# A change to a kernel

A Trainium2 kernel in Tile. Each change is traced through the code before it is run; then its result is given, and at the end why.

## The reference

~~~python
import numpy as np
import jax
import jax.numpy as jnp
def _softmax(x, axis=-1):
    return jax.nn.softmax(x, axis=axis)
def _gelu(x):
    return jax.nn.gelu(x, approximate=True)
def _silu(x):
    return jax.nn.silu(x)
def _sigmoid(x):
    return jax.nn.sigmoid(x)
def _layernorm(x, axis=-1, eps=1e-05):
    m = jnp.mean(x, axis=axis, keepdims=True)
    v = jnp.var(x, axis=axis, keepdims=True)
    return (x - m) / jnp.sqrt(v + eps)
def _scatter_add(tgt, idx, src, axis=0):
    return tgt.at[idx].add(src)
def _segment_sum(src, seg, n):
    return jax.ops.segment_sum(src, seg, n)
kernel_name = 'mk_adaln_ffn_d1_seqx_r2_f89b1b'
def setup_inputs(seed: int=0):
    np.random.seed(seed)
    _w = jnp.asarray
    def _rec_inputs():
        import jax
        import jax.numpy as jnp
        _rk = jax.random.key(seed)
        x = -7.109e-05 + 0.9999 * jax.random.normal(jax.random.fold_in(_rk, 1), (8, 1024, 512), jnp.float32)
        _lenS = 1024 - jax.random.randint(jax.random.fold_in(_rk, 7), (8,), 0, max(1, 1024 // 4) + 1, jnp.int32)
        _lenS2 = 1024 - jax.random.randint(jax.random.fold_in(_rk, 8), (8,), 0, max(1, 1024 // 4) + 1, jnp.int32)
        cond_512 = 0.0061147 + 1.02565 * jax.random.normal(jax.random.fold_in(_rk, 11), (8, 256), jnp.float32)
        return (x, cond_512)
    x, cond_512 = _rec_inputs()
    def _L0_cond_setup():
        import jax, jax.numpy as jnp
        import numpy as np
        W_DIM = 256
        CLAMP = 256.0
        key = jax.random.key(seed)
        ks = jax.random.split(key, 6)
        B, L, C = (8, 4096, 512)
        return {'x': jax.random.normal(ks[0], (B, L, C), dtype=jnp.float32), 'w': jax.random.normal(ks[1], (B, W_DIM), dtype=jnp.float32), 'weight': jax.random.normal(ks[2], (C, C), dtype=jnp.float32), 'bias': jax.random.normal(ks[3], (C,), dtype=jnp.float32), 'affine_w': jax.random.normal(ks[4], (C, W_DIM), dtype=jnp.float32), 'affine_b': jnp.ones((C,), dtype=jnp.float32)}
    _L0_cond_all = _L0_cond_setup()
    _L0_cond_in = {k: v for k, v in _L0_cond_all.items() if k in ('weight', 'bias', 'affine_w', 'affine_b')}
    del _L0_cond_all
    def _L0_ffn_setup():
        import jax, jax.numpy as jnp
        import numpy as np
        B, T, C = (1, 2048, 512)
        E, K = (64, 8)
        G, TG = (8, 4)
        H, HS = (256, 1024)
        STD = 0.02
        def _route(xf, router_w, e_bias):
            S = xf.shape[0]
            scores = jax.nn.sigmoid(xf @ router_w.T)
            sb = scores + e_bias
            epg = E // G
            grp = jax.lax.top_k(sb.reshape(S, G, epg), K // TG)[0].sum(-1)
            gidx = jax.lax.top_k(grp, TG)[1]
            gmask = jnp.zeros((S, G), bool).at[jnp.arange(S)[:, None], gidx].set(True)
            emask = jnp.repeat(gmask, epg, axis=1)
            masked = jnp.where(emask, sb, -jnp.inf)
            topk_idx = jax.lax.top_k(masked, K)[1]
            w = jnp.take_along_axis(scores, topk_idx, axis=1)
            w = w / (w.sum(-1, keepdims=True) + 1e-20)
            return (topk_idx, w)
        key = jax.random.key(seed)
        ks = jax.random.split(key, 9)
        return {'x': jax.random.normal(ks[0], (B, T, C), jnp.float32), 'router_w': jax.random.normal(ks[1], (E, C), jnp.float32) * C ** (-0.5), 'e_bias': jnp.zeros((E,), jnp.float32), 'gate_w': jax.random.normal(ks[2], (E, C, H), jnp.float32) * STD, 'up_w': jax.random.normal(ks[3], (E, C, H), jnp.float32) * STD, 'down_w': jax.random.normal(ks[4], (E, H, C), jnp.float32) * STD, 'sh_gate_w': jax.random.normal(ks[5], (C, HS), jnp.float32) * STD, 'sh_up_w': jax.random.normal(ks[6], (C, HS), jnp.float32) * STD, 'sh_down_w': jax.random.normal(ks[7], (HS, C), jnp.float32) * STD}
    _L0_ffn_all = _L0_ffn_setup()
    _L0_ffn_in = {k: v for k, v in _L0_ffn_all.items() if k in ('router_w', 'e_bias', 'gate_w', 'up_w', 'down_w', 'sh_gate_w', 'sh_up_w', 'sh_down_w')}
    del _L0_ffn_all
    return {'x': x, 'cond_512': cond_512, 'L0_cond_weight': _L0_cond_in['weight'], 'L0_cond_bias': _L0_cond_in['bias'], 'L0_cond_affine_w': _L0_cond_in['affine_w'], 'L0_cond_affine_b': _L0_cond_in['affine_b'], 'L0_ffn_router_w': _L0_ffn_in['router_w'], 'L0_ffn_e_bias': _L0_ffn_in['e_bias'], 'L0_ffn_gate_w': _L0_ffn_in['gate_w'], 'L0_ffn_up_w': _L0_ffn_in['up_w'], 'L0_ffn_down_w': _L0_ffn_in['down_w'], 'L0_ffn_sh_gate_w': _L0_ffn_in['sh_gate_w'], 'L0_ffn_sh_up_w': _L0_ffn_in['sh_up_w'], 'L0_ffn_sh_down_w': _L0_ffn_in['sh_down_w']}
def reference(x, cond_512, L0_cond_weight, L0_cond_bias, L0_cond_affine_w, L0_cond_affine_b, L0_ffn_router_w, L0_ffn_e_bias, L0_ffn_gate_w, L0_ffn_up_w, L0_ffn_down_w, L0_ffn_sh_gate_w, L0_ffn_sh_up_w, L0_ffn_sh_down_w):
    import jax
    import jax.numpy as jnp
    def _L0_cond_ref(x, w, weight, bias, affine_w, affine_b):
        import jax, jax.numpy as jnp
        import numpy as np
        W_DIM = 256
        CLAMP = 256.0
        B, L, C = x.shape
        gain = 1.0 / np.sqrt(W_DIM).astype(np.float32)
        styles = w @ (affine_w * gain).T + affine_b
        ws = weight[None, :, :] * styles[:, None, :]
        dcoefs = jax.lax.rsqrt(jnp.sum(ws * ws, axis=2) + 1e-08)
        xm = x * styles[:, None, :]
        y = jnp.einsum('blc,oc->blo', xm, weight)
        y = y * dcoefs[:, None, :]
        y = jnp.clip(y + bias, -CLAMP, CLAMP)
        return y
    def _L0_ffn_ref(x, router_w, e_bias, gate_w, up_w, down_w, sh_gate_w, sh_up_w, sh_down_w):
        import jax, jax.numpy as jnp
        import numpy as np
        B, T, C = (1, 2048, 512)
        E, K = (64, 8)
        G, TG = (8, 4)
        H, HS = (256, 1024)
        STD = 0.02
        def _route(xf, router_w, e_bias):
            S = xf.shape[0]
            scores = jax.nn.sigmoid(xf @ router_w.T)
            sb = scores + e_bias
            epg = E // G
            grp = jax.lax.top_k(sb.reshape(S, G, epg), K // TG)[0].sum(-1)
            gidx = jax.lax.top_k(grp, TG)[1]
            gmask = jnp.zeros((S, G), bool).at[jnp.arange(S)[:, None], gidx].set(True)
            emask = jnp.repeat(gmask, epg, axis=1)
            masked = jnp.where(emask, sb, -jnp.inf)
            topk_idx = jax.lax.top_k(masked, K)[1]
            w = jnp.take_along_axis(scores, topk_idx, axis=1)
            w = w / (w.sum(-1, keepdims=True) + 1e-20)
            return (topk_idx, w)
        Bq, Tq, Cq = x.shape
        xf = x.reshape(Bq * Tq, Cq)
        shared = jax.nn.silu(xf @ sh_gate_w) * (xf @ sh_up_w) @ sh_down_w
        topk_idx, w = _route(xf, router_w, e_bias)
        fe = topk_idx.reshape(-1)
        order = jnp.argsort(fe, stable=True)
        tok = order // K
        sorted_x = xf[tok]
        group_sizes = jnp.bincount(fe, length=E).astype(jnp.int32)
        g = jax.lax.ragged_dot(sorted_x, gate_w, group_sizes)
        u = jax.lax.ragged_dot(sorted_x, up_w, group_sizes)
        h = jax.nn.silu(g) * u
        o = jax.lax.ragged_dot(h, down_w, group_sizes)
        o = o * w.reshape(-1)[order][:, None]
        routed = jnp.zeros_like(xf).at[tok].add(o)
        return (shared + routed).reshape(Bq, Tq, Cq)
    x = x + _L0_ffn_ref(_L0_cond_ref(x, cond_512, L0_cond_weight, L0_cond_bias, L0_cond_affine_w, L0_cond_affine_b), L0_ffn_router_w, L0_ffn_e_bias, L0_ffn_gate_w, L0_ffn_up_w, L0_ffn_down_w, L0_ffn_sh_gate_w, L0_ffn_sh_up_w, L0_ffn_sh_down_w)
    return x
_drawn_inputs = setup_inputs
def setup_inputs(seed=0):
    import zlib
    import numpy as np
    out = dict(_drawn_inputs(seed))
    spreads = {'L0_cond_affine_b': (1.0, 0.6), 'L0_ffn_e_bias': (0.0, 1.361)}
    factors = {'L0_ffn_router_w': 3.278}
    for name, (base, spread) in spreads.items():
        noise = np.random.default_rng([zlib.crc32(name.encode()), seed]).standard_normal(out[name].shape)
        drawn = base * np.exp(spread * noise) if base else spread * noise
        out[name] = jnp.asarray(drawn.astype(out[name].dtype))
    for name, factor in factors.items():
        out[name] = (out[name] * factor).astype(out[name].dtype)
    return out
~~~

## The kernel

This version passes the check below. Parts that the changes do not touch are left out, as marked.

~~~python
from contextlib import ExitStack
import numpy as np
import concourse.bacc as bacc
import concourse.bass as bass
import concourse.tile as tile
from concourse import mybir
from concourse._compat import with_exitstack
from concourse.bass_utils import run_bass_kernel_spmd
F32 = mybir.dt.float32
F32R = mybir.dt.float32r
I32 = mybir.dt.int32
AF = mybir.ActivationFunctionType
# ... lines 13 to 15 left out
PSUM = bass.MemoryType.PSUM
IOA = bass.IndirectOffsetOnAxis
P = 128
B, L, C = 8, 1024, 512
N = B * L
WD = 256
E, K, H, HS = 64, 8, 256, 1024
G, EPG, TG = 8, 8, 4
TT = 512
NT = N // TT
# ... lines 26 to 51 stand in the diff
    nc = tc.nc
    V, S, PE, GP, SP = nc.vector, nc.scalar, nc.tensor, nc.gpsimd, nc.sync
    def sub(o, a, b):
        V.tensor_tensor(o, a, b, ALU.subtract)
    def split(hi, lo, src):
        S.copy(hi, src)
        sub(lo, src, hi.bitcast(F32))
    y_d = nc.dram_tensor("y_d", [N + NTRASH, C], F32).ap()
    yT_d = nc.dram_tensor("yT_d", [NT, P, KC * TT], F32).ap()
    tab_d = nc.dram_tensor("tab_d", [P * NSB, 2], I32).ap()
    pp = ctx.enter_context(tc.tile_pool(name="pp", bufs=1, reuse_waits="tile"))
    cs = pp.tile([P, C_END], F32, name="cs")
    ident = cs[:, C_ID:C_ID + P]
    ones = cs[:, C_ONE:C_ONE + P]
    idr = pp.tile([P, P], F32R, name="idr")
    tokw = pp.tile([P, NSB, 2], I32, name="tokw")
    iexp = pp.tile([1, NE], I32, name="iexp")
# ... lines 69 to 75 stand in the diff
    hp = dctx.enter_context(tc.tile_pool(name="hp", bufs=2, reuse_waits="tile"))
    psg = dctx.enter_context(tc.tile_pool(name="psg", bufs=3, space=PSUM, reuse_waits="tile"))
    score = rp.tile([P, NB, E], F32, name="score")
    mask = rp.tile([P, E, NB], F32, name="mask")
    ebb = rp.tile([P, E], F32, name="ebb")
# ... lines 81 to 83 left out
    def gate_up(j, c):
        yh, yl = ys[j]
        pr = []
        for q in range(2):
            p_ = psg.tile([P, TT], F32, name="gu")
            n = 0
            for k in range(KC):
                for w_, y_ in ((guh[c], yh), (guh[c], yl), (gul[c], yh)):
                    PE.matmul(p_, lhsT=w_[:, q * KC + k], rhs=y_[k], start=n == 0, stop=n == 3 * KC - 1)
                    n += 1
            pr.append(p_)
        hb[j, c] = pr
    def hidden(j, c):
        pr = hb[j, c]
        h = hp.tile([P, TT], F32, name="h", bufs=1)
        hh = hp.tile([P, TT], F32R, name="hh")
        hl = hp.tile([P, TT], F32R, name="hl")
        S.activation(h, pr[0], AF.Silu)
        V.tensor_tensor(h, h, pr[1], ALU.mult)
# ... lines 103 to 131 left out
        V.tensor_reduce(m1, s4, axis=AX.X, op=ALU.max)
        yield 1.3
        V.tensor_tensor(e4, s4, m1.unsqueeze(2).to_broadcast([P, NG, EPG]), ALU.is_equal)
        V.tensor_reduce(cn, e4, axis=AX.X, op=ALU.add)
        yield 1.3
        V.scalar_tensor_tensor(e4, e4, -BIG, s4, ALU.mult, ALU.add)
        V.tensor_reduce(m2, e4, axis=AX.X, op=ALU.max)
# ... lines 139 to 166 left out
    with ExitStack() as actx:
        wa = actx.enter_context(tc.tile_pool(name="wa", bufs=1, reuse_waits="tile"))
        xa = actx.enter_context(tc.tile_pool(name="xa", bufs=2, reuse_waits="tile"))
        psa = actx.enter_context(tc.tile_pool(name="psa", bufs=1, space=PSUM, reuse_waits="tile"))
# ... lines 171 to 178 left out
        wv = wT.rearrange("(k p) o -> k p o", p=P)
# ... lines 180 to 199 left out
        def styles():
            ps0 = []
            for m in range(KC):
                tag = "py" if m < KC - 1 else "psm"
                ps0.append(psa.tile([P, B], F32, name="ps0", tag=tag, bufs=3 if m < KC - 1 else 1))
# ... lines 205 to 242 left out
            h = xa.tile([P, TT], F32R, name="xh", bufs=6)
            l = xa.tile([P, TT], F32R, name="xl", bufs=6)
# ... lines 245 to 249 left out
        def cond(j, m, each=lambda k: None):
# ... lines 251 to 254 left out
            yh.append(yp.tile([P, TT], F32R, name="yh"))
            yl.append(yp.tile([P, TT], F32R, name="yl"))
            py = psa.tile([P, TT], F32, name="py", bufs=3)
# ... lines 258 to 289 left out
        def rows(j, m):
# ... lines 291 to 310 left out
        with tc.manual_schedule(engines={ET.PE, ET.Activation, ET.DVE}):
            styles()
            for j in range(NT):
# ... lines 314 to 318 left out
                for m in range(KC):
                    if j == 0 and m == 0:
                        cond(0, 0, demod_sum)
                        cond(0, 1)
                        demodulation()
                    elif j or m > 1:
                        cond(j, m)
# ... lines 326 to 334 left out
                if j == 0:
                    V.tensor_copy(idr, ident)
                    split(rhl[:, :, 0], rhl[:, :, 1], rr)
                if j in GUA:
                    load_gu(GUA.index(j))
            cond_lo(NT - 1, KC - 1)
            ys[NT - 1] = st[NT - 1][1:]
            gate_up(NT - 1, 0)
            scores(NT - 2)
# ... lines 344 to 497 stand in the diff
        psb = bctx.enter_context(tc.tile_pool(name="psb", bufs=1, space=PSUM, reuse_waits="tile"))
        sbt = rctx.enter_context(tc.tile_pool(name="sbt", bufs=1, side="right", reuse_waits="tile"))
        psr = rctx.enter_context(tc.tile_pool(name="psr", bufs=1, space=PSUM, side="right", reuse_waits="tile"))
        dnh, dnl = {}, {}
        def fetch_dn(hc):
            gur["d", hc] = xb.tile([P, C], F32, name="dnr", tag="gur")
            SP.dma_start(gur["d", hc], shdn[hc * P:(hc + 1) * P])
        def load_dn(hc):
            raw = gur.pop(("d", hc))
            dnh[hc] = pools["swb"].tile([P, C], F32R, name=f"dnh{hc}")
            dnl[hc] = pools["swb"].tile([P, C], F32R, name=f"dnl{hc}")
            split(dnh[hc], dnl[hc], raw)
        def route_slots():
            for c in range(NB // NBC):
                for cost in route_mask(c):
                    yield cost
            rt = sbt.tile([P, E], F32, name="rt")
            for a in range(0, E, 16):
# ... lines 516 to 595 stand in the diff
            for i, a in enumerate(range(0, E, 8)):
                sc = rp.tile([P, 8, NB], F32, name="sc", tag="sb")
                scf = sc.rearrange("p e b -> p (e b)")
                mk = mask[:, a:a + 8]
                V.tensor_tensor_scan(scf, ones[:, 0:1].to_broadcast([P, 8 * NB]), mk.rearrange("p e b -> p (e b)"), last, ALU.mult, ALU.add)
                V.tensor_copy(car[:, i:i + 1], scf[:, 8 * NB - 1:])
                last = car[:, i:i + 1]
# ... lines 603 to 613 stand in the diff
                bl = slice(c * 8, (c + 1) * 8)
                mv = mask[:, :, bl].rearrange("p e b -> p b e")
                p8 = sbt.tile([P, 8, 8], F32, name="p8")
                for b in range(8):
                    V.max(p8[:, b], mv[:, b])
                yield 1.1
                w8 = sbt.tile([P, 8, 8], F32, name="w8")
                for k in range(K):
                    q = rp.tile([P, 8, E], F32, name="q", tag="e1")
                    V.tensor_tensor(q, mv, p8[:, :, k:k + 1].to_broadcast([P, 8, E]), ALU.is_equal)
                    V.tensor_tensor(q, q, score[:, bl], ALU.mult)
                    V.tensor_reduce(w8[:, :, k:k + 1], q, axis=AX.X, op=ALU.add)
                    yield 1.9
                ws = sbt.tile([P, 8], F32, name="ws")
                V.tensor_reduce(ws, w8, axis=AX.X, op=ALU.add)
                V.tensor_scalar(ws, ws, 1.0e-20, None, ALU.add)
                V.reciprocal(ws, ws)
                tw = twa[:, c]
                V.tensor_tensor(tw[:, :, :, 1].bitcast(F32), w8, ws.unsqueeze(2).to_broadcast([P, 8, 8]), ALU.mult)
                GP.iota(tw[:, :, :, 0], pattern=[[P, 8], [0, 8]], base=c * 8 * P, channel_multiplier=1)
                V.tensor_scalar(p8, p8, -1.0, None, ALU.add)
                si = sbt.tile([P, 8, 8], I32, name="si")
                lo = sbt.tile([P, 8, 8], I32, name="lo")
                yield 1.7
                rr_ = sbt.tile([P, 8, 8], F32, name="rr_")
                r1 = sbt.tile([P, 8, 8], F32, name="r1")
                r2 = sbt.tile([P, 8, 8], F32, name="r2")
# ... lines 641 to 647 stand in the diff
                    V.tensor_scalar(o_, rr_, gp[:, b:b + 1], gs[:, b:b + 1], ALU.is_ge, ALU.mult)
                    if b < TBITS - 1:
                        V.tensor_tensor(r1, r1, r2, ALU.max)
                V.tensor_scalar(si, si, 7, None, ALU.logical_shift_right)
                V.tensor_tensor(si, si, r1, ALU.add)
                V.scalar_tensor_tensor(ad, lo, float(NSB), si, ALU.mult, ALU.add)
                yield 1.8
                for b in range(8):
                    for k in range(K):
                        i_ = GP.indirect_dma_start(tab_d, IOA(ad[:, b, k:k + 1], 0), tw[:, b, k], None)
                        i_ = getattr(i_, "ins", i_)
                        if c or b or k:
                            tc.declare_no_dep(i_, group="slots", reason="each slot is written once")
                        tc.add_to_no_dep_group("slots", i_)
                    yield 0
# ... lines 663 to 669 stand in the diff
        def fetch_y(j, k):
            gur["y", j, k] = xb.tile([P, TT], F32, name="yr", tag="gur")
            SP.dma_start(gur["y", j, k], yT_d[j, :, k * TT:(k + 1) * TT])
        def load_y(j, k):
            yh, yl = ys.setdefault(j, ([], []))
            yh.append(yp.tile([P, TT], F32R, name="yh"))
            yl.append(yp.tile([P, TT], F32R, name="yl"))
            split(yh[k], yl[k], gur.pop(("y", j, k)))
        acc = {}
        def down(j, c):
            hh, hl = hb.pop((j, c))
            if c == 0:
                acc[j] = [psb.tile([P, C], F32, name=f"po{s}") for s in range(4)]
            for s in range(4):
                ts = slice(s * P, (s + 1) * P)
                for n, (h_, w_) in enumerate(((hh, dnh), (hh, dnl), (hl, dnh))):
                    PE.matmul(acc[j][s], lhsT=h_[:, ts], rhs=w_[c], start=c == 0 and n == 0, stop=c == HC - 1 and n == 2)
        xn = {}
        def fetch_res(j):
            for s in range(4):
                r = j * TT + s * P
                xn[s] = xb.tile([P, C], F32, name="xn", bufs=4)
                SP.dma_start(xn[s], x[r:r + P])
        def finish(j):
            for s in range(4):
                r = j * TT + s * P
                V.tensor_tensor(xn[s], xn[s], acc[j][s], ALU.add)
                SP.dma_start(out[r:r + P], xn[s])
            del acc[j]
        with tc.manual_schedule(engines={ET.PE, ET.SP, ET.Activation, ET.DVE}):
            order = [NT - 1] + list(range(NT - 1))
            steps = [(j, c) for j in order for c in range(HC)]
            todo = []
            def fetch(f, g, *a):
                f(*a)
                todo.append((g, a))
            fetch(fetch_dn, load_dn, 0)
            for i, (j, c) in enumerate(steps):
                nxt = steps[i + HC][0] if i + HC < len(steps) else None
                if i:
                    gate_up(j, c)
                now, todo[:] = todo[:], []
                if c == HC - 1:
                    for g, a in now:
# ... lines 714 to 716 left out
                if c < HC - 1:
                    for g, a in now:
                        g(*a)
                if i == len(steps) - 3:
                    assert next(rgen, None) is None
                    rctx.close()
                    c0 = cctx.enter_context(tc.tile_pool(name="c0", bufs=1, side="right", reuse_waits="tile"))
                    psc0 = cctx.enter_context(tc.tile_pool(name="psc0", bufs=1, space=PSUM, side="right", reuse_waits="tile"))
                    allot(c0, kinds, FIRST)
                    allot(psc0, pkinds, dict(pt=1))
# ... lines 727 to 735 stand in the diff
                        finish(steps[i - 1][0])
                if i + 1 < HC:
                    fetch(fetch_dn, load_dn, i + 1)
                if i + len(GUA) < HC:
                    fetch(lambda hc: fetch_gu(hc, xb, 2), load_gu, i + len(GUA))
                if nxt is not None and c >= 4:
                    for k in ((0,), (1,), (2, 3), ())[c - 4]:
                        fetch(fetch_y, load_y, nxt, k)
# ... lines 744 to 752 stand in the diff
    dctx.close()
    with cctx:
        allot(cctx.enter_context(tc.tile_pool(name="cp", bufs=1, reuse_waits="tile")), kinds, None)
        allot(cctx.enter_context(tc.tile_pool(name="psc", bufs=1, space=PSUM, reuse_waits="tile")), pkinds, None)
# ... lines 757 to 772 stand in the diff
)
def _layout(i):
    f = {k: np.asarray(v) for k, v in i.items()}
    a = {}
    x2 = f["x"].reshape(N, C)
# ... lines 778 to 781 left out
    a["vecs"] = np.stack([f["L0_cond_bias"].reshape(KC, P).T, f["L0_cond_affine_b"].reshape(KC, P).T], 1)
# ... lines 783 to 785 left out
    gu_ = lambda w: w.reshape(E, KC, 4, 32, H).transpose(0, 1, 3, 2, 4).reshape(E, P, KC * H)
    dn_ = f["L0_ffn_down_w"].reshape(E, 2, P, C).transpose(0, 2, 1, 3).reshape(E, P, 2 * C)
    a["wexp"] = np.concatenate([gu_(f["L0_ffn_gate_w"]), gu_(f["L0_ffn_up_w"]), dn_], 2)
    gu = np.stack([f["L0_ffn_sh_gate_w"], f["L0_ffn_sh_up_w"]], 0)
# ... lines 790 to 792 left out
    return {k: np.ascontiguousarray(v) for k, v in a.items()}
def kernel(**inputs):
# ... lines 795 to 797 left out
    for name, shape in _SHAPES.items():
        assert arrays[name].shape == shape, (name, arrays[name].shape)
        args.append(nc.dram_tensor(f"in_{name}", shape, F32, kind="ExternalInput").ap())
# ... lines 801 to 805 left out
~~~

## The check

Each version is built for the chip and then run in the instruction-level simulator with its race detector on. The run must end, and the outputs must be finite and agree with the reference within bounds. A version can fail by a data race, a semaphore race, a deadlock, NaN or inf, wrong values, a read of memory that it has not written, or a refusal by the build. The simulator fills memory that was never written with NaN and refuses most reads of bytes that still belong to an earlier tile. Tile gives a tile its slot at its first write; tiles of one tag take their slots in the order in which the code first writes them, while other ready work may be reordered; a deadlock over slots is found when the kernel is built.

## Change 1, to the kernel above

~~~diff
--- before.py
+++ after.py
@@ -26,26 +26,28 @@
 NB = N // P
 KC = C // P
 HC = HS // P
-IT = 256
-NU = N * K // IT
-NX = E // 2
-NSB = (NU + NX) * 2
+QT = 512
+NU = N * K // QT
+NX = E // 4
+NSB = (NU + NX) * 4
 NH = E
-NF = NU - NH // 2
-NE = NH + NF + NX
-NTRASH = 2 * P
-TBITS = 5
+NP = E
+NF = NU - NH // 4 - NP // 2
+NE = NH + NP + NF + NX
+NTRASH = 4 * P
+TBITS = 4
 GROUPS = [(b, 1 << b) for b in range(TBITS - 1, -1, -1)] + [(TBITS, 1)]
 BIG = 1.0e30
 C_ID, C_TRI, C_CUM, C_ONE, C_IOTA = 0, 128, 256, 320, 448
-C_END = C_IOTA + NH + NF + 16
+C_GRP = C_IOTA + NH + NP + NF
+C_END = C_GRP + 8
 def _consts():
     c = np.zeros((P, C_END), np.float32)
     c[:, C_ID:C_ID + P] = np.eye(P)
     c[:, C_TRI:C_TRI + P] = np.triu(np.ones((P, P)), 1)
     c[:E, C_CUM:C_CUM + E] = np.triu(np.ones((E, E)))
     c[:, C_ONE:C_ONE + P] = 1.0
-    c[:, C_IOTA:C_END] = np.concatenate([np.arange(NH), NH + 2 * np.arange(NF), 2 * np.arange(16)])[None, :]
+    c[:, C_IOTA:C_END] = np.concatenate([np.arange(NH), NH + 2 * np.arange(NP), NH + 2 * NP + 4 * np.arange(NF), 4 * np.arange(8)])[None, :]
     return c
 @with_exitstack
 def body(ctx, tc, xT, x, condT, wT, vecs, affT, rwT, ebias, wexp, shgu, shdn, cst, out):
@@ -69,7 +71,7 @@
     tbit = pp.tile([P, 8], I32, name="tbit")
     dctx = ExitStack()
     rctx, cctx = ExitStack(), ExitStack()
-    FIRST = dict(xgm=6, wgm=2, wdm=3, dh=1, dl=1, gh=1, gl=1, xh=1, xl=1)
+    FIRST = dict(xg=2, wg=2, wd=3, gh=1, gl=1, xh=1, xl=1)
     sw = rctx.enter_context(tc.tile_pool(name="sw", bufs=1, side="right", reuse_waits="tile"))
     rp = rctx.enter_context(tc.tile_pool(name="rp", bufs=1, side="right", reuse_waits="tile"))
     yp = dctx.enter_context(tc.tile_pool(name="yp", bufs=6, reuse_waits="tile"))
@@ -344,154 +346,202 @@
             hidden(NT - 1, 0)
             logits(NT - 1)
             scores(NT - 1)
-    wg = {"main": [None] * 2, "tail": [None] * 2}
-    wd = {"main": [None] * 3, "tail": [None] * 3}
-    xg = {"main": [None] * 6, "tail": [None] * 4}
-    gh, gl, xh, xl, dh, dl, hh, hl = ([None] * 3 for _ in range(8))
-    pt, pg, pu, po, hf = ([None] * 2 for _ in range(5))
-    oc = [None] * 4
+    wg, xg, gh, gl, xh, xl, dh, dl, hh, hl, hf, oc, pt, po = ([None] * 2 for _ in range(14))
+    pg = [None] * 4
+    wd = [None] * 3
     kinds = [
-        (wg["main"], [P, 2048], F32, "wgm"), (wd["main"], [P, 1024], F32, "wdm"), (xg["main"], [P, C], F32R, "xgm"),
-        (gh, [P, 2048], F32R, "gh"), (gl, [P, 2048], F32R, "gl"), (xh, [P, KC, IT], F32R, "xh"), (xl, [P, KC, IT], F32R, "xl"),
-        (dh, [P, 1024], F32R, "dh"), (dl, [P, 1024], F32R, "dl"), (hh, [P, 2, IT], F32R, "hh"), (hl, [P, 2, IT], F32R, "hl"),
-        (hf, [P, 2, IT], F32, "hf"), (oc, [P, C], F32, "oc"),
-        (wg["tail"], [P, 2048], F32, "wgt"), (wd["tail"], [P, 1024], F32, "wdt"), (xg["tail"], [P, C], F32R, "xgt"),
+        (wg, [P, 2048], F32, "wg"), (wd, [P, 1024], F32, "wd"), (xg, [P, 4, C], F32R, "xg"),
+        (gh, [P, 2048], F32R, "gh"), (gl, [P, 2048], F32R, "gl"), (xh, [P, KC, QT], F32R, "xh"), (xl, [P, KC, QT], F32R, "xl"),
+        (dh, [P, 1024], F32R, "dh"), (dl, [P, 1024], F32R, "dl"), (hh, [P, 2, QT], F32R, "hh"), (hl, [P, 2, QT], F32R, "hl"),
+        (hf, [P, QT], F32, "hf"), (oc, [P, 4, C], F32, "oc"),
     ]
-    pkinds = [
-        (pt, [P, KC, P], F32R, "pt"), (pg, [P, 2, IT], F32, "pg"), (pu, [P, 2, IT], F32, "pu"), (po, [P, C], F32, "po"),
-    ]
+    pkinds = [(pt, [P, KC, P], F32R, "pt"), (pg, [P, QT], F32, "pg"), (po, [P, C], F32, "po")]
     def allot(pool, kinds, most):
         for lst, shape, dt, name in kinds:
             for q in range(min(len(lst), most.get(name, len(lst)) if most else len(lst))):
                 if lst[q] is None and (not most or name in most):
                     lst[q] = pool.tile(shape, dt, name=f"{name}{q}")
     held = {}
+    bank = [0]
+    turn = {"now": [], "before": []}
+    def behind():
+        turn["before"], turn["now"] = turn["now"] or turn["before"], []
+    def queued(i_):
+        i_ = getattr(i_, "ins", i_)
+        for p in turn["before"]:
+            tc.add_manual_dep(i_, p.name, mybir.DependencyInfo(mybir.DependencyClass.NoSync, mybir.DependencyReason.DATA), reason="the order of GpSimd's transfers")
+        turn["now"].append(i_)
+        return i_
+    def next_pg():
+        bank[0] += 1
+        return pg[bank[0] % 4]
     class Unit:
-        def __init__(self, unit, block, nb, rings, seq, turn, a, b):
-            self.unit, self.block, self.nb, self.t = unit, block, nb, rings
-            self.seq, self.turn, self.a, self.b = seq, turn, a, b
-            self.q = seq % 2
-            self.loaded, self.ready = "", False
-        def x(self, s):
-            r = xg[self.t]
-            return r[(2 * self.turn + s) % len(r)]
-    def load(u, when=None, parts="gdx"):
-        u.loaded += parts
+        def __init__(self, unit, block, nb, i):
+            self.unit, self.block, self.nb, self.q, self.d = unit, block, nb, i % 2, i % 3
+            self.loaded, self.ready = False, False
+    def load(u, when=None):
+        u.loaded = True
         e = SP.value_load(iexp[0:1, u.unit:u.unit + 1], min_val=0, max_val=E - 1)
-        for a, ws in enumerate((wg[u.t], wd[u.t])):
-            if "gd"[a] not in parts:
-                continue
-            q = u.turn % len(ws)
-            src = wexp[bass.ds(e, 1), :, 2048 * a:2048 + 1024 * a].rearrange("a p f -> p (a f)")
-            c, had = when, held.pop((u.t, a, q), None)
+        for name, q, dst, lo, n in (("g", u.q, wg[u.q], 0, 2048), ("d", u.d, wd[u.d], 2048, 1024)):
+            src = wexp[bass.ds(e, 1), :, lo:lo + n].rearrange("a p f -> p (a f)")
+            c, had = when, held.pop((name, q), None)
             if when is None:
                 c = None if had is None else e != had
-                held[u.t, a, q] = e
+                held[name, q] = e
             if c is None:
-                SP.dma_start(ws[q], src)
+                SP.dma_start(dst, src)
             else:
-                SP.dma_start(ws[q], src, cond=c)
-        for s in range(u.nb if "x" in parts else 0):
-            GP.indirect_dma_start(u.x(s).bitcast(F32), None, y_d, IOA(tokw[:, u.block + s, 0:1], 0))
-    def prep_x(u, s, p_):
+                SP.dma_start(dst, src, cond=c)
+        behind()
+        for s in range(u.nb):
+            queued(GP.indirect_dma_start(xg[u.q][:, s].bitcast(F32), None, y_d, IOA(tokw[:, u.block + s, 0:1], 0)))
+    def turn_x(u, s):
         for k in range(KC):
-            PE.transpose(p_[:, k], u.x(s)[:, k * P:(k + 1) * P], idr)
+            PE.transpose(pt[s % 2][:, k], xg[u.q][:, s, k * P:(k + 1) * P], idr)
+    def prep_x(u, s):
+        p_ = pt[s % 2]
         sl = slice(s * P, (s + 1) * P)
-        S.copy(xh[u.a][:, :, sl], p_.bitcast(F32))
-        sub(xl[u.a][:, :, sl], p_.bitcast(F32), xh[u.a][:, :, sl].bitcast(F32))
-    def prep_w(u):
-        w_, h_, l_ = wg[u.t][u.turn % 2], gh[u.a], gl[u.a]
-        for c in range(0, 2048, 1024):
-            split(h_[:, c:c + 1024], l_[:, c:c + 1024], w_[:, c:c + 1024])
-    def gate_up_c(u, between):
-        h, g_, u_ = hf[u.q], pg[u.q], pu[u.q]
-        if u.nb == 1:
-            n = 0
-            for k in range(KC):
-                for x_, w_ in ((xh, gh), (xl, gh), (xh, gl)):
-                    wv = w_[u.a].rearrange("p (o k h) -> p k o h", o=2, k=KC)
-                    PE.matmul(g_, lhsT=x_[u.a][:, k, :P], rhs=wv[:, k], start=n == 0, stop=n == 3 * KC - 1)
-                    n += 1
-                if k == 1:
-                    between()
-            split(dh[u.b], dl[u.b], wd[u.t][u.turn % 3])
-            S.activation(h[:, 0], g_[:, 0], AF.Silu)
-            V.tensor_tensor(h[:, 0], h[:, 0], g_[:, 1], ALU.mult)
-            return
-        for o, p_ in ((0, g_), (1024, u_)):
+        S.copy(xh[u.q][:, :, sl], p_.bitcast(F32))
+        sub(xl[u.q][:, :, sl], p_.bitcast(F32), xh[u.q][:, :, sl].bitcast(F32))
+    def prep_w(u, c):
+        sl = slice(c * 1024, (c + 1) * 1024)
+        split(gh[u.q][:, sl], gl[u.q][:, sl], wg[u.q][:, sl])
+    def prep_d(u):
+        split(dh[u.q], dl[u.q], wd[u.d])
+    def part(u, o, m, out):
+        n, w = 0, u.nb * P
+        for k in range(KC):
+            c = 1024 * o + k * H + m * P
+            for w_, x_ in ((gh, xh), (gh, xl), (gl, xh)):
+                PE.matmul(out, lhsT=w_[u.q][:, c:c + P], rhs=x_[u.q][:, k, :w], start=n == 0, stop=n == 3 * KC - 1)
+                n += 1
+    def half(u, i, out):
+        n = 0
+        for k in (0, 1) if i == 0 else (2, 3):
+            for x_, w_ in ((xh, gh), (xl, gh), (xh, gl)):
+                wv = w_[u.q].rearrange("p (o k h) -> p k o h", o=2, k=KC)
+                PE.matmul(out.rearrange("p (o h) -> p o h", o=2), lhsT=x_[u.q][:, k, :P], rhs=wv[:, k], start=n == 0 and i == 0, stop=n == 5 and i == 1)
+                n += 1
+    def gate_up_c(u):
+        if u.nb == 4:
             for m in range(2):
-                n = 0
-                for k in range(KC):
-                    c = o + k * H + m * P
-                    for w_, x_ in ((gh, xh), (gh, xl), (gl, xh)):
-                        PE.matmul(p_[:, m], lhsT=w_[u.a][:, c:c + P], rhs=x_[u.a][:, k], start=n == 0, stop=n == 3 * KC - 1)
-                        n += 1
-            if o == 0:
-                between()
-        split(dh[u.b], dl[u.b], wd[u.t][u.turn % 3])
-        S.activation(h, g_, AF.Silu)
-        V.tensor_tensor(h, h, u_, ALU.mult)
-        split(hh[u.b], hl[u.b], h)
+                g_, u_ = next_pg(), next_pg()
+                h = hf[m]
+                part(u, 0, m, g_)
+                yield None
+                part(u, 1, m, u_)
+                def first(g_=g_, u_=u_, h=h):
+                    S.activation(h, g_, AF.Silu)
+                    V.tensor_tensor(h, h, u_, ALU.mult)
+                def second(h=h, m=m):
+                    split(hh[u.q][:, m], hl[u.q][:, m], h)
+                yield first, second
+        elif u.nb == 2:
+            g_, u_ = next_pg(), next_pg()
+            h = hf[u.q]
+            for o, p_ in ((0, g_), (1, u_)):
+                for m in range(2):
+                    part(u, o, m, p_[:, m * 256:(m + 1) * 256])
+                    if o == 0 and m == 1:
+                        yield lambda: S.activation(h, g_, AF.Silu), lambda: None
+                    elif m == 0:
+                        yield None
+            def second():
+                o_ = [a[u.q][:, :, :256] for a in (hh, hl)]
+                split(*o_, h.rearrange("p (m s) -> p m s", m=2))
+            yield lambda: V.tensor_tensor(h, h, u_, ALU.mult), second
+        else:
+            p_ = next_pg()
+            h = hf[u.q]
+            half(u, 0, p_)
+            yield None
+            half(u, 1, p_)
+            def first():
+                S.activation(h[:, :256], p_[:, :256], AF.Silu)
+                V.tensor_tensor(h[:, :256], h[:, :256], p_[:, 256:], ALU.mult)
+            yield first, lambda: None
     def turn_h(u):
-        h, p_ = hf[u.q], pu[u.q]
+        p_ = next_pg()
         for m in range(2):
-            PE.transpose(p_[:, m, :P], h[:, 0, m * P:(m + 1) * P], ident)
-        split(hh[u.b][:, :, :P], hl[u.b][:, :, :P], p_[:, :, :P])
+            PE.transpose(p_[:, m * P:(m + 1) * P], hf[u.q][:, m * P:(m + 1) * P], ident)
+        split(hh[u.q][:, :, :P], hl[u.q][:, :, :P], p_[:, :2 * P].rearrange("p (m s) -> p m s", m=2))
     def down_c(u):
-        prev = None
+        prev = []
+        behind()
         for s in range(u.nb):
-            p_ = po[(u.seq + s) % 2]
+            p_ = po[s % 2]
             n = 0
             for k in range(2):
                 for h_, w_ in ((hh, dh), (hh, dl), (hl, dh)):
-                    PE.matmul(p_, lhsT=h_[u.b][:, k, s * P:(s + 1) * P], rhs=w_[u.b][:, k * C:(k + 1) * C], start=n == 0, stop=n == 5)
+                    PE.matmul(p_, lhsT=h_[u.q][:, k, s * P:(s + 1) * P], rhs=w_[u.q][:, k * C:(k + 1) * C], start=n == 0, stop=n == 5)
                     n += 1
-            ob = oc[(2 * u.seq + s) % 4]
-            wgt = tokw[:, u.block + s, 1:2].bitcast(F32)
-            S.mul(ob, p_, wgt)
-            i_ = GP.indirect_dma_start(out, IOA(tokw[:, u.block + s, 0:1], 0), ob, None, compute_op=ALU.add)
-            i_ = getattr(i_, "ins", i_)
-            if s:
-                tc.declare_no_dep(i_, prev, reason="an item's rows differ")
-            prev = i_
+            S.mul(oc[u.q][:, s], p_, tokw[:, u.block + s, 1:2].bitcast(F32))
+            i_ = queued(GP.indirect_dma_start(out, IOA(tokw[:, u.block + s, 0:1], 0), oc[u.q][:, s], None, compute_op=ALU.add))
+            for p in prev:
+                tc.declare_no_dep(i_, p, reason="a unit's rows differ")
+            prev.append(i_)
     def step(j, units):
         last = units[j - 1] if j >= 1 else None
-        def between():
-            if last is not None and last.nb == 1:
+        cur = units[j] if 0 <= j < len(units) else None
+        nxt = units[j + 1] if 0 <= j + 1 < len(units) else None
+        for u in units[max(j + 1, 0):j + 3]:
+            if not u.loaded:
+                load(u)
+        todo = []
+        if nxt is not None and not nxt.ready:
+            todo = list(range(nxt.nb))
+        turned = last is None or last.nb > 1
+        turns, w = len(todo), 0
+        def turn_more(n):
+            got = [todo.pop(0) for _ in range(min(n, len(todo)))]
+            for s in got:
+                turn_x(nxt, s)
+            return got
+        ask = 1 if cur is None or cur.nb > 1 else 2
+        for i, after in enumerate(gate_up_c(cur) if cur is not None else ()):
+            got = turn_more(ask)
+            if not turned:
                 turn_h(last)
-        for u in units[max(j + 1, 0):j + 3]:
-            rest = "".join(q for q in "gdx" if q not in u.loaded)
-            if rest:
-                load(u, None, rest)
-        if 0 <= j + 1 < len(units) and not units[j + 1].ready:
-            for s in range(units[j + 1].nb):
-                prep_x(units[j + 1], s, pt[(units[j + 1].seq + s) % 2])
-            prep_w(units[j + 1])
-        if 0 <= j < len(units):
-            gate_up_c(units[j], between)
-        else:
-            between()
+                turned = True
+            if after is None:
+                for s in got:
+                    prep_x(nxt, s)
+                if i == 2:
+                    prep_d(cur)
+                continue
+            after[0]()
+            for s in got:
+                prep_x(nxt, s)
+            after[1]()
+            if cur.nb == 1:
+                prep_d(cur)
+            if nxt is not None and not nxt.ready:
+                for c in range(w, w + 1 if cur.nb > 1 else 2):
+                    prep_w(nxt, c)
+                w += 1
+        while todo:
+            for s in turn_more(2):
+                prep_x(nxt, s)
+        if cur is None and nxt is not None and not nxt.ready:
+            for c in range(2):
+                prep_w(nxt, c)
+        if not turned:
+            turn_h(last)
         if last is not None:
             down_c(last)
-    units, nh, nf = [], 0, 0
-    for i in range(NH + NF):
-        if i % 9 in (6, 8):
-            units.append(Unit(nh, nh, 1, "tail", i, nh, i % 3, i % 3))
-            nh += 1
-        else:
-            units.append(Unit(NH + nf, NH + 2 * nf, 2, "main", i, nf, i % 3, i % 3))
-            nf += 1
-    groups, r, turn = {}, 0, 0
-    for n, (b, size) in enumerate(GROUPS):
-        j = 9 * (9 + 4 * n) + 2
-        fa = [q for q in range(3) if q != (j + 1) % 3]
-        fb = [q for q in range(3) if q != j % 3]
-        groups[j] = (b, [
-            Unit(NH + NF + r + q, 2 * (NU + r + q), 2, "tail", j + 1 + q, turn + q, fa[q % 2], fb[q % 2])
-            for q in range(size)
-        ])
+    units, count = [], [0, 0, 0]
+    for i in range(NH + NP + NF):
+        kind = (0, 2, 1, 2, 0, 2, 1, 2, 0, 1, 2, 0, 1)[i % 13]
+        n = count[kind]
+        count[kind] += 1
+        units.append((
+            lambda: Unit(n, n, 1, i), lambda: Unit(NH + n, NH + 2 * n, 2, i), lambda: Unit(NH + NP + n, NH + 2 * NP + 4 * n, 4, i),
+        )[kind]())
+    assert count == [NH, NP, NF]
+    groups, r = [], 0
+    for b, size in GROUPS:
+        groups.append((b, [Unit(NH + NP + NF + r + q, 4 * (NU + r + q), 4, q) for q in range(size)]))
         r += size
-        turn += size
     with ExitStack() as bctx:
         pools["swb"] = bctx.enter_context(tc.tile_pool(name="swb", bufs=1, reuse_waits="tile"))
         xb = bctx.enter_context(tc.tile_pool(name="xb", bufs=2, reuse_waits="tile"))
@@ -516,80 +566,92 @@
                 V.tensor_reduce(rt[:, a:a + 16], mask[:, a:a + 16], axis=AX.X, op=ALU.add)
                 yield 1.1
             ps = psr.tile([P, 512], F32, name="ps")
-            ecnt = sbt.tile([E, 8], F32, name="ecnt")
+            ecnt = sbt.tile([E, 12], F32, name="ecnt")
             eci = sbt.tile([E, 4], I32, name="eci")
             PE.matmul(ps[:E, 0:1], lhsT=rt, rhs=ones[:, 0:1], start=True, stop=True)
             V.tensor_scalar(ecnt[:, 0:1], ps[:E, 0:1], float(P - 1), None, ALU.add)
             V.tensor_copy(eci[:, 0:1], ecnt[:, 0:1])
             V.tensor_scalar(eci[:, 0:1], eci[:, 0:1], 7, None, ALU.logical_shift_right)
-            V.tensor_scalar(eci[:, 1:2], eci[:, 0:1], 1, None, ALU.logical_shift_right)
-            V.tensor_scalar(eci[:, 2:3], eci[:, 0:1], 1, None, ALU.bitwise_and)
-            V.tensor_copy(ecnt[:, 1:3], eci[:, 1:3])
-            yield 1.5
-            PE.matmul(ps[:E, 1:3], lhsT=cs[:E, C_CUM:C_CUM + E], rhs=ecnt[:, 1:3], start=True, stop=True)
-            PE.matmul(ps[:, 3:5], lhsT=ones[:E], rhs=ecnt[:, 1:3], start=True, stop=True)
-            V.tensor_copy(ecnt[:, 3:5], ps[:E, 1:3])
-            ti = sbt.tile([P, 4], I32, name="ti")
+            V.tensor_scalar(eci[:, 1:2], eci[:, 0:1], 2, None, ALU.logical_shift_right)
+            V.tensor_scalar(eci[:, 2:3], eci[:, 0:1], 1, 1, ALU.logical_shift_right, ALU.bitwise_and)
+            V.tensor_scalar(eci[:, 3:4], eci[:, 0:1], 1, None, ALU.bitwise_and)
+            V.tensor_copy(ecnt[:, 1:4], eci[:, 1:4])
+            yield 1.7
+            PE.matmul(ps[:E, 1:4], lhsT=cs[:E, C_CUM:C_CUM + E], rhs=ecnt[:, 1:4], start=True, stop=True)
+            PE.matmul(ps[:, 4:7], lhsT=ones[:E], rhs=ecnt[:, 1:4], start=True, stop=True)
+            ti = sbt.tile([P, 8], I32, name="ti")
             tf = sbt.tile([P, 4], F32, name="tf")
             tb = sbt.tile([P, 2, 8], I32, name="tb")
             gp = sbt.tile([P, 8], F32, name="gp")
             gs = sbt.tile([P, 8], F32, name="gs")
-            V.tensor_scalar(ti[:, 0:1], ps[:, 4:5], 1.0, None, ALU.add)
+            V.tensor_scalar(ti[:, 0:1], ps[:, 6:7], 1.0, None, ALU.add)
             V.tensor_scalar(ti[:, 1:2], ti[:, 0:1], 1, None, ALU.logical_shift_right)
             V.tensor_copy(tf[:, 0:1], ti[:, 1:2])
-            V.tensor_scalar(ti[:, 2:3], ps[:, 3:4], tf[:, 0:1], float(-NU), ALU.add, ALU.add)
-            V.tensor_scalar(tbit[:, TBITS:TBITS + 1], ti[:, 2:3], TBITS, None, ALU.logical_shift_right)
-            V.tensor_tensor(ti[:, 3:4], ti[:, 2:3], tbit[:, TBITS:TBITS + 1], ALU.subtract)
-            yield 1.2
+            V.tensor_scalar(ti[:, 2:3], ps[:, 5:6], tf[:, 0:1], 1.0, ALU.add, ALU.add)
+            V.tensor_scalar(ti[:, 3:4], ti[:, 2:3], 1, None, ALU.logical_shift_right)
+            V.tensor_copy(tf[:, 1:2], ti[:, 3:4])
+            V.tensor_scalar(ti[:, 4:5], ps[:, 4:5], tf[:, 1:2], float(-NU), ALU.add, ALU.add)
+            V.tensor_scalar(tbit[:, TBITS:TBITS + 1], ti[:, 4:5], TBITS, None, ALU.logical_shift_right)
+            V.tensor_tensor(ti[:, 5:6], ti[:, 4:5], tbit[:, TBITS:TBITS + 1], ALU.subtract)
+            yield 1.8
             off = 0
             for b in range(TBITS - 1, -1, -1):
-                V.tensor_scalar(tbit[:, b:b + 1], ti[:, 3:4], b, 1, ALU.logical_shift_right, ALU.bitwise_and)
-                V.tensor_scalar(tb[:, 0, b:b + 1], ti[:, 3:4], b + 1, b + 1, ALU.logical_shift_right, ALU.logical_shift_left)
-                V.tensor_scalar(tb[:, 1, b:b + 1], tb[:, 0, b:b + 1], -2.0, 2.0 * off, ALU.mult, ALU.add)
+                V.tensor_scalar(tbit[:, b:b + 1], ti[:, 5:6], b, 1, ALU.logical_shift_right, ALU.bitwise_and)
+                V.tensor_scalar(tb[:, 0, b:b + 1], ti[:, 5:6], b + 1, b + 1, ALU.logical_shift_right, ALU.logical_shift_left)
+                V.tensor_scalar(tb[:, 1, b:b + 1], tb[:, 0, b:b + 1], -4.0, 4.0 * off, ALU.mult, ALU.add)
                 off += 1 << b
             yield 1.5
             V.tensor_copy(gp[:, :TBITS], tb[:, 0, :TBITS])
             V.memset(gp[:, TBITS:TBITS + 1], float(off))
             V.tensor_tensor(gs[:, :TBITS], tb[:, 1, :TBITS], tbit[:, :TBITS], ALU.mult)
-            V.tensor_scalar(ecnt[:, 5:6], ecnt[:, 3:4], tf[:E, 0:1], 2.0, ALU.add, ALU.mult)
+            V.tensor_scalar(ecnt[:, 4:5], ps[:E, 1:2], tf[:E, 1:2], 4.0, ALU.add, ALU.mult)
+            V.tensor_scalar(ecnt[:, 5:6], ps[:E, 2:3], tf[:E, 0:1], 2.0, ALU.add, ALU.mult)
+            V.tensor_copy(ecnt[:, 6:7], ps[:E, 3:4])
             g2 = sbt.tile([E, 8], F32, name="g2")
             ex = sbt.tile([E, NX], F32, name="ex")
-            V.tensor_scalar(g2[:, :TBITS + 1], gp[:E, :TBITS + 1], 2.0, 2.0 * NU, ALU.mult, ALU.add)
+            V.tensor_scalar(g2[:, :TBITS + 1], gp[:E, :TBITS + 1], 4.0, 4.0 * NU, ALU.mult, ALU.add)
             off = 0
             for b, n in GROUPS:
-                V.tensor_scalar(ex[:, off:off + n], cs[:E, C_END - 16:C_END - 16 + n], g2[:, b:b + 1], None, ALU.add)
+                V.tensor_scalar(ex[:, off:off + n], cs[:E, C_GRP:C_GRP + n], g2[:, b:b + 1], None, ALU.add)
                 off += n
-            yield 1.5
+            yield 1.8
             ic = sbt.tile([E, NE], F32, name="ic")
-            for o, blk in ((0, cs[:E, C_IOTA:C_END - 16]), (NH + NF, ex)):
+            for o, blk in ((0, cs[:E, C_IOTA:C_GRP]), (NE - NX, ex)):
                 q = ic[:, o:o + blk.shape[-1]]
                 V.tensor_scalar(q, blk, ecnt[:, 4:5], None, ALU.is_ge)
                 V.scalar_tensor_tensor(q, blk, ecnt[:, 5:6], q, ALU.is_ge, ALU.add)
+                V.scalar_tensor_tensor(q, blk, ecnt[:, 6:7], q, ALU.is_ge, ALU.add)
             PE.matmul(ps[:1, 192:192 + NE], lhsT=ones[:E, 0:1], rhs=ic, start=True, stop=True)
-            dg = sbt.tile([E, 3, E], F32, name="dg")
-            e6 = sbt.tile([E, 4], F32, name="e6")
-            V.tensor_scalar(e6[:, 1:2], ecnt[:, 5:6], float(P), None, ALU.mult)
-            V.scalar_tensor_tensor(e6[:, 0:1], ecnt[:, 1:2], -float(IT), e6[:, 1:2], ALU.mult, ALU.add)
-            V.tensor_tensor(e6[:, 2:3], ecnt[:, 4:5], ecnt[:, 2:3], ALU.subtract)
+            dg = sbt.tile([E, 5, E], F32, name="dg")
+            e6 = sbt.tile([E, 8], F32, name="e6")
+            V.tensor_scalar(e6[:, 1:2], ecnt[:, 4:5], float(P), None, ALU.mult)
+            V.scalar_tensor_tensor(e6[:, 0:1], ecnt[:, 1:2], -float(QT), e6[:, 1:2], ALU.mult, ALU.add)
+            V.scalar_tensor_tensor(e6[:, 2:3], ecnt[:, 2:3], -2.0, ecnt[:, 5:6], ALU.mult, ALU.add)
             V.scalar_tensor_tensor(e6[:, 2:3], e6[:, 2:3], float(P), e6[:, 1:2], ALU.mult, ALU.subtract)
-            yield 1.8
-            for q in range(3):
+            V.scalar_tensor_tensor(e6[:, 3:4], ecnt[:, 2:3], 2.0 * P, e6[:, 1:2], ALU.mult, ALU.add)
+            V.tensor_tensor(e6[:, 4:5], ecnt[:, 6:7], ecnt[:, 3:4], ALU.subtract)
+            V.tensor_tensor(e6[:, 4:5], e6[:, 4:5], ecnt[:, 5:6], ALU.subtract)
+            V.tensor_scalar(e6[:, 4:5], e6[:, 4:5], float(P), None, ALU.mult)
+            yield 2.0
+            for q in range(5):
                 V.tensor_scalar(dg[:, q], ident[:E, :E], e6[:, q:q + 1], None, ALU.mult)
             ie = sbt.tile([1, 2, NE], F32, name="ie")
             V.tensor_scalar(ie[:, 0], ps[:1, 192:192 + NE], E - 0.5, -float(E), ALU.is_gt, ALU.mult)
             V.tensor_tensor(ie[:, 1], ie[:, 0], ps[:1, 192:192 + NE], ALU.add)
+            V.tensor_scalar(ie[:, 0], ie[:, 1], E - 0.5, -float(E), ALU.is_gt, ALU.mult)
+            V.tensor_tensor(ie[:, 1], ie[:, 0], ie[:, 1], ALU.add)
             V.tensor_scalar(iexp, ie[:, 1], float(E - 1), None, ALU.min)
             PE.matmul(ps[:, 64:128], lhsT=cs[:, C_TRI:C_TRI + P], rhs=rt, start=True, stop=True)
-            PE.matmul(ps[:, 192:192 + 3 * E], lhsT=ones[:E], rhs=dg.rearrange("p a e -> p (a e)"), start=True, stop=True)
-            yield 2.0
+            PE.matmul(ps[:, 192:192 + 5 * E], lhsT=ones[:E], rhs=dg.rearrange("p a e -> p (a e)"), start=True, stop=True)
+            yield 2.5
             bs = sbt.tile([P, E], F32, name="bs")
             ec = sbt.tile([P, E], F32, name="ec")
-            odd = sbt.tile([P, 2, E], F32, name="odd")
+            odd = sbt.tile([P, 4, E], F32, name="odd")
             V.tensor_tensor_scan(ec, ones[:, 0:1].to_broadcast([P, E]), rt, 0.0, ALU.mult, ALU.add)
             V.tensor_tensor(bs, rt, ec, ALU.subtract)
             V.tensor_tensor(bs, bs, ps[:, 64:128], ALU.add)
             V.tensor_tensor(bs, bs, ps[:, 192:192 + E], ALU.add)
-            V.tensor_copy(odd, ps[:, 192 + E:192 + 3 * E].rearrange("p (a e) -> p a e", e=E))
+            V.tensor_copy(odd, ps[:, 192 + E:192 + 5 * E].rearrange("p (a e) -> p a e", e=E))
             yield 1.3
             last = 0.0
             car = sbt.tile([P, 8], F32, name="car")
@@ -603,11 +665,15 @@
                 V.tensor_tensor(sc, sc, bs[:, a:a + 8].unsqueeze(2).to_broadcast([P, 8, NB]), ALU.add)
                 yield 1.9
                 dd = rp.tile([P, 8, NB], F32, name="dd", tag="e1")
-                V.tensor_tensor(dd, sc, odd[:, 0, a:a + 8].unsqueeze(2).to_broadcast([P, 8, NB]), ALU.is_gt)
-                V.tensor_tensor(dd, dd, odd[:, 1, a:a + 8].unsqueeze(2).to_broadcast([P, 8, NB]), ALU.mult)
+                d2 = rp.tile([P, 8, NB], F32, name="d2")
+                for d_, o_ in ((dd, 0), (d2, 2)):
+                    V.tensor_tensor(d_, sc, odd[:, o_, a:a + 8].unsqueeze(2).to_broadcast([P, 8, NB]), ALU.is_gt)
+                    V.tensor_tensor(d_, d_, odd[:, o_ + 1, a:a + 8].unsqueeze(2).to_broadcast([P, 8, NB]), ALU.mult)
+                    yield 1.4
+                V.tensor_tensor(dd, dd, d2, ALU.add)
                 V.tensor_tensor(sc, sc, dd, ALU.add)
                 V.tensor_tensor(mk, mk, sc, ALU.mult)
-                yield 1.9
+                yield 2.1
             twa = tokw[:, :N * K // P].rearrange("p (c b k) w -> p c b k w", b=8, k=K)
             ada = sbt.tile([P, NB // 8, 8, K], I32, name="ada")
             for c in range(NB // 8):
@@ -641,7 +707,7 @@
                 ad = ada[:, c]
                 V.tensor_copy(si, p8)
                 V.tensor_scalar(lo, si, P - 1, None, ALU.bitwise_and)
-                V.tensor_scalar(ad, si, 8, None, ALU.logical_shift_right)
+                V.tensor_scalar(ad, si, 9, None, ALU.logical_shift_right)
                 V.tensor_scalar(rr_, ad, float(-NU), None, ALU.add)
                 for b in range(TBITS - 1, -1, -1):
                     o_ = r1 if b == TBITS - 1 else r2
@@ -663,7 +729,7 @@
             GP.dma_start(tokw, tab_d.rearrange("(p s) w -> p s w", p=P))
             yield 0
         tini = tokw
-        GP.iota(tini[:, :, 0].rearrange("p (s two) -> p s two", two=2), pattern=[[0, NSB // 2], [P, 2]], base=N, channel_multiplier=1)
+        GP.iota(tini[:, :, 0].rearrange("p (s four) -> p s four", four=4), pattern=[[0, NSB // 4], [P, 4]], base=N, channel_multiplier=1)
         GP.memset(tini[:, :, 1], 0)
         SP.dma_start(tab_d.rearrange("(p s) w -> p s w", p=P), tini)
         rgen = route_slots()
@@ -727,9 +793,11 @@
                     load(units[0])
                     load(units[1])
                 if i == len(steps) - 2:
-                    prep_w(units[0])
+                    prep_w(units[0], 0)
+                    prep_w(units[0], 1)
                 if i == len(steps) - 1:
-                    prep_x(units[0], 0, pt[0])
+                    turn_x(units[0], 0)
+                    prep_x(units[0], 0)
                 if i:
                     down(*steps[i - 1])
                     if c == 0:
@@ -744,9 +812,8 @@
                 if c == HC - 1:
                     fetch_res(j)
                 spent = 0.0
-                while i and spent < 2.0:
+                while i and spent < 3.6:
                     spent += next(rgen, 9.0)
-            prep_x(units[0], 1, pt[0])
             units[0].ready = True
             down(*steps[-1])
             finish(NT - 2)
@@ -757,16 +824,15 @@
         with tc.manual_schedule(engines={ET.PE, ET.SP, ET.Activation, ET.DVE}):
             bits = [nc.values_load(tbit[0:1, b:b + 1], min_val=0, max_val=1) for b in range(TBITS + 1)]
             for j in range(-1, len(units) + 1):
-                for b, tail in [groups[j + 2]] if j + 2 in groups else []:
-                    for it in tail[:2]:
-                        load(it, bits[b] > 0)
                 step(j, units)
-                for b, tail in [groups[j]] if j in groups else []:
-                    with tc.If(bits[b] > 0):
-                        for q in range(-1, len(tail) + 1):
-                            step(q, tail)
-                    for q in [q for q in held if q[0] == "tail"]:
-                        del held[q]
+            for b, tail in groups:
+                held.clear()
+                load(tail[0], bits[b] > 0)
+                turn["now"], turn["before"] = [], []
+                with tc.If(bits[b] > 0):
+                    for q in range(-1, len(tail) + 1):
+                        step(q, tail)
+                turn["now"], turn["before"] = [], []
 _SHAPES = dict(
     xT=(NT, P, KC * TT), x=(N, C), condT=(WD, B), wT=(C, C), vecs=(P, 2, KC), affT=(WD, C), rwT=(C, E),
     ebias=(1, E), wexp=(E, P, 3072), shgu=(HC, P, 2 * KC * P), shdn=(HS, C), cst=(P, C_END),
~~~

### Trace

1. The hunks, in order.
   - Constants: `QT = 512`, units of four, two or one block, `NP`, `TBITS = 4`, `C_GRP`, `NTRASH = 4 * P`.
   - `FIRST`: first tiles of pool `c0`.
   - Expert phase: `kinds`, `pkinds`, `Unit`, `load`, `gate_up_c`, `turn_h`, `down_c`, `step`, the unit list, and GpSimd order edges.
   - Routing: `ecnt`, `ti`, `e6`, `dg`, `odd` and bank `ps`; new tile `d2` in `rp`; shift 8 becomes 9; the `tini` iota.
   - Drivers: `prep_w`/`turn_x`/`prep_x` near the end of the shared phase, the budget of 3.6, and the tails after the main loop.

2. Sizes. N*K = 65536, so NU = 128, NX = 16, NSB = 144*4 = 576 (as before: 288*2). NF = 128-16-32 = 80 and NE = 64+64+80+16 = 224. `C_GRP` = 448+208 = 656 and `C_END` = 664. The concatenation in `_consts` has 64+64+80+8 = 216 = 664-448 columns. GROUPS is (3,8),(2,4),(1,2),(0,1),(4,1), which sums to 16 = NX, and the largest slice is 8 wide. The 13-entry pattern has four 0s, four 1s and five 2s; times 16 this is 64, 64, 80, so `assert count == [NH, NP, NF]` holds.

3. Does the block layout fit? Total blocks lie between 512 and 575. Singles start at 0, pairs at 2*tf0 with tf0 = ceil(s1/2), quads at 4*tf1 with tf1 = ceil((s2+tf0)/2). Overflow quads are total minus 128, from 0 to 16. Value 16 gives `tbit[4]` = 1 and a remainder of 15. Singles end by 64 and pairs by 192, where the four-block units begin. A pair or quad placed lower falls to smaller, aligned units, so every unit has one expert.

4. `iexp`. Each block counts the ends at or below it in three families. Singles give 0..63, pairs 64+e, quads 128+e. The two `is_gt` subtractions of 64 bring each to e. The gap after the singles counts 64 and becomes 0; the end count 192 becomes 64, and `min` makes it 63. Both uses of `ie` are SBUF operands after the first PSUM read. Correct.

5. Token positions. `e6[0]` is 128 times the quad start, `e6[1]` the quad end, `e6[2]` the pair start minus the quad end. `e6[3]` is the quad end plus 256 per pair, and `e6[4]` the single start minus the pair end. Adding both shifts for the last block gives single start minus (quad end + 256*pairs). Both compares read `sc` before `V.tensor_tensor(sc, sc, dd, ALU.add)`. `odd` 0..3 maps to `e6` 1..4, which matches `o_` of 0 and 2. Positions stay below 73728, exact in fp32.

6. Overflow relocation. `gs` = 4*(off - start) on set bits, the sum of the skipped higher groups. It does not fall as b falls, so the `max` chain picks the right one. For overflow 16 all shifts are 0 and quad 15 is the `TBITS` group. The scale is blocks, as `si` after `>> 7`. `ex` uses 4*(NU+gp)+4q, the position before relocation, as the ends need.

7. Bank `ps`. `192 + 5 * E` = 512 fills the bank exactly; 192+224 = 416. The later matmul at 192 overwrites the `iexp` counts after `ie` has read them, in program order. A `start` clears bits and not data, by the Trainium skill's PSUM page, so columns 1:7 stay readable.

8. PSUM count. Shared phase: `psg` 3, `psb` 4, `psr` 1, with `psc0` (`pt0`) replacing `psr` after `rctx.close()`. Expert phase: pt 2, pg 4, po 2 = 8. It fits.

9. SBUF. `kinds` total: wg 16, wd 12, xg 16, gh 16, gl 16, xh 16, xl 16, dh 8, dl 8, hh 8, hl 8, hf 4, oc 16 = 160 KiB, against 196 before. `FIRST`: 16+16+12+8+8+8+8 = 76 KiB against 72. `d2` adds 2 KiB to `rp`, while `cs` and `iexp` shrink by 736 bytes. The shared-phase total depends on omitted lines (`GUA`, `load_gu`), so a small space risk remains open.

10. First trips. Before the loop, units 0 (one block, q 0) and 1 (four blocks, q 1) are loaded, and `gh0`, `xh0`, `pt0` are among the first tiles. Step(-1) does nothing further. Step(0) loads unit 2 into `wg[0]`, `xg[0]`, `wd[2]`, all prepared or unused by then. `ask` = 2: i=0 turns blocks 0 and 1 and prepares them; i=1 turns 2 and 3, then `prep_d`, then both `prep_w` halves. Complete.

11. Middle trip, `cur.nb == 4`. Yields are None, pair, None, pair; at most one block of `nxt` is turned at each. `prep_d` runs at i == 2, `prep_w` c=0 at i=1 and c=1 at i=3. For nb 2 the yields have the same shape, since o=1, m=1 yields nothing in the loop. Does `hf[m]` destroy a previous single unit's `hf`? `turn_h(last)` runs at i=0, and the first write of `hf[0]` is `first()` at i=1. It is safe.

12. `pg` rotation. With nb 4 the banks are b+1, b+2, `turn_h` b+3, then b+4 and b+5 = b+1. b+1 was read by `first()` before that write. A single unit's open group in b+1 is interrupted only by transposes into b+2. The two column groups of nb 2 run one after the other. `dh[j%2]` was last read by `down_c` of unit j-2 in step j-1. `wd[(j+2)%3]` was read by `prep_d` in step j-1. No stale read results.

13. Scatter-adds. The Trainium skill's DMA page warns that accumulates touching the same bytes lose additions. Rows within a unit differ: one expert has distinct tokens, and the iota gives four trash ranges by block mod 4. Quads start at multiples of 4 and pairs at even blocks, so the no-dependency claim over `prev` is true. The rows reach N+511, within `N + NTRASH`. The fill of the trash rows of `y_d` and the size of `out` are in omitted lines.

14. Order edges. Gathers for unit j+3 come behind the scatters of unit j-1, whose matmuls end step j. Those need no gather later than unit j+2's, so no cycle forms if the edge makes the later transfer follow. The argument direction of `add_manual_dep(i_, p.name, ...)` is the one open point. `turn` is cleared around each `If`, so no edge crosses it.

15. Tails. `held.clear()` precedes each conditional `load(tail[0], ...)`, which records nothing, so the next load of that slot is unconditional. Step(-1) inside the `If` loads `tail[1]` and prepares `tail[0]` in two pairs. The last step runs `down_c`. Expert registers kept inside one `If` are discarded before the next group.

16. Generator. The added yields cost about 24 units, while the allowance rises from 2.0 to 3.6 on over 120 steps. `assert next(rgen, None) is None` is met with more room than before.

17. Weighing. Routing arithmetic, buffers and banks all close. The riskiest new access is the set of four unordered scatter-adds, closed by the iota `pattern=[[0, NSB // 4], [P, 4]]` and the one-expert alignment. What remains is unseen: the shared-phase space, the trash-row setup and the edge direction. The forecast is a pass.

Verdict before the run: it passes the check (chance of passing: 77 in 100).

### Result

The version passed the check. It also gave the right result on a Trainium2 chip.

## Why change 1 passed

A near version gave wrong values:

~~~text
output 0 (8, 1024, 512): relative error 3.381e-02 (under 2e-2 is asked for); farthest at (4, 328, 74): -0.0010918338084593415 for 0.2782979905605316
~~~

From that version to this one:

~~~diff
--- before.py
+++ after.py
@@ -72,5 +72,5 @@
     dctx = ExitStack()
     rctx, cctx = ExitStack(), ExitStack()
-    FIRST = dict(xg=2, wg=2, wd=2, gh=1, gl=1, xh=1, xl=1)
+    FIRST = dict(xg=2, wg=2, wd=3, gh=1, gl=1, xh=1, xl=1)
     sw = rctx.enter_context(tc.tile_pool(name="sw", bufs=1, side="right", reuse_waits="tile"))
     rp = rctx.enter_context(tc.tile_pool(name="rp", bufs=1, side="right", reuse_waits="tile"))
@@ -347,6 +347,7 @@
             logits(NT - 1)
             scores(NT - 1)
-    wg, wd, xg, gh, gl, xh, xl, dh, dl, hh, hl, hf, oc, pt, po = ([None] * 2 for _ in range(15))
+    wg, xg, gh, gl, xh, xl, dh, dl, hh, hl, hf, oc, pt, po = ([None] * 2 for _ in range(14))
     pg = [None] * 4
+    wd = [None] * 3
     kinds = [
         (wg, [P, 2048], F32, "wg"), (wd, [P, 1024], F32, "wd"), (xg, [P, 4, C], F32R, "xg"),
@@ -376,17 +377,16 @@
         return pg[bank[0] % 4]
     class Unit:
-        def __init__(self, unit, block, nb, q):
-            self.unit, self.block, self.nb, self.q = unit, block, nb, q % 2
+        def __init__(self, unit, block, nb, i):
+            self.unit, self.block, self.nb, self.q, self.d = unit, block, nb, i % 2, i % 3
             self.loaded, self.ready = False, False
     def load(u, when=None):
         u.loaded = True
         e = SP.value_load(iexp[0:1, u.unit:u.unit + 1], min_val=0, max_val=E - 1)
-        had = held.pop(u.q, None)
-        c = when
-        if when is None:
-            c = None if had is None else e != had
-            held[u.q] = e
-        for dst, lo, n in ((wg[u.q], 0, 2048), (wd[u.q], 2048, 1024)):
+        for name, q, dst, lo, n in (("g", u.q, wg[u.q], 0, 2048), ("d", u.d, wd[u.d], 2048, 1024)):
             src = wexp[bass.ds(e, 1), :, lo:lo + n].rearrange("a p f -> p (a f)")
+            c, had = when, held.pop((name, q), None)
+            if when is None:
+                c = None if had is None else e != had
+                held[name, q] = e
             if c is None:
                 SP.dma_start(dst, src)
@@ -408,5 +408,5 @@
         split(gh[u.q][:, sl], gl[u.q][:, sl], wg[u.q][:, sl])
     def prep_d(u):
-        split(dh[u.q], dl[u.q], wd[u.q])
+        split(dh[u.q], dl[u.q], wd[u.d])
     def part(u, o, m, out):
         n, w = 0, u.nb * P
~~~

The easiest place to break is the ring of raw down weights. At the top of `step(j, units)`, `for u in units[max(j + 1, 0):j + 3]` loads unit j+2. Only later in that step does `prep_d(cur)` read unit j's weights.

The passing code keeps them apart with `wd = [None] * 3`, `i % 3` and `split(dh[u.q], dl[u.q], wd[u.d])`. The load writes slot (j+2)%3, last read by `prep_d` of unit j-1 in step j-1. Units j and j+1 hold the other two slots.

In the near version both `wg` and `wd` used `q % 2`. Unit j+2's down weights went into `wd[j % 2]` before `prep_d` read it for unit j. Tile orders accesses as the code writes them, so the split waited for the new load and took another unit's matrix. It stayed right only where both units had the same expert, or where the list had no unit j+2. That gives no race and no NaN, only finite wrong rows, as in `relative error 3.381e-02`. The message names no buffer; the tie comes from the differing lines.

`wg` needs only two slots, because `prep_w(nxt, c)` reads unit j's gate and up weights in step j-1, before that load. The separate keys `held[name, q]` keep the skip condition matched to each ring. The rule comes from the code: a ring must cover every unit loaded but not yet split.

The trace in hindsight. Step 12 decided it: "`wd[(j+2)%3]` was read by `prep_d` in step j-1". Step 17 nevertheless ranked the scatter-adds as riskiest.

False: step 12, "interrupted only by transposes into b+2". The pattern never puts two singles in a row, so no `turn_h` runs in a single's step; the interrupting transposes are `turn_x` into `pt`. Step 4, "after the first PSUM read": the first `ie[:, 1]` operation reads `ps` again, so there are two PSUM reads. Step 16, "about 24 units": 8 × 3.0 plus 1.8 is 25.8.

Steps 9, 13 and 14 left space, trash rows and edge direction open on unprinted lines or builder behaviour. The pass settles that it fits and runs without deadlock, with correct results here.

To carry over. When a software pipeline loads unit j+2 at the top of step j, find for each raw buffer the step of its last read in program order: a buffer still read in step j needs three slots, one already read in step j-1 needs two.
